# A change to a kernel

A Trainium2 kernel in raw Bass. Each change is traced through the code before it is run; then its result is given, and at the end why.

## The inputs

From the reference program:

~~~python
kernel_name = 'mk_conv_seq_d2_conv_nhwc512_r4_3c9ce2'
~~~

The reference program's inputs, by name, type and shape:

~~~text
x: float32 [4, 32, 32, 128]
L0_conv_attn_mask: float32 [16, 64, 64]
L0_conv_norm1_g: float32 [128]
L0_conv_norm1_b: float32 [128]
L0_conv_qkv_w: float32 [384, 128]
L0_conv_qkv_b: float32 [384]
L0_conv_proj_w: float32 [128, 128]
L0_conv_proj_b: float32 [128]
L0_conv_norm2_g: float32 [128]
L0_conv_norm2_b: float32 [128]
L0_conv_fc1_w: float32 [1024, 128]
L0_conv_fc1_b: float32 [1024]
L0_conv_fc2_w: float32 [128, 512]
L0_conv_fc2_b: float32 [128]
L1_conv_Wq: float32 [128, 16]
L1_conv_bq: float32 [16]
L1_conv_Wk: float32 [128, 16]
L1_conv_bk: float32 [16]
L1_conv_Wv: float32 [128, 128]
L1_conv_bv: float32 [128]
L1_conv_gamma: float32 [1]
~~~

## The kernel

This version passes the check below. Parts that the changes do not touch are left out, as marked.

~~~python
from contextlib import ExitStack
import concourse.bass as bass
import numpy as np
from concourse import mybir
F32 = mybir.dt.float32
F16 = mybir.dt.float16
BF16 = mybir.dt.bfloat16
ALU = mybir.AluOpType
ACT = mybir.ActivationFunctionType
AX = mybir.AxisListType
B, H, W, DIM = 4, 32, 32, 128
WIN, SHIFT = 8, 4
HEADS, HD = 16, 8
NWIN = (H // WIN) * (W // WIN)
WTOK = WIN * WIN
PAIRS = NWIN * B // 2
TOK = B * H * W
CHUNK = 512
CHUNKS = TOK // CHUNK
TPC = CHUNK // 128
# ... lines 21 to 23 left out
NB = H * W
# ... lines 25 to 28 left out
ROWS = 32
HP = HEADS // 2
MAXROW = 3 * HD
def at(start, size):
    return bass.ds(start, size)
def build(nc, t):
    ctx = ExitStack()
    with ctx:
        def sb(name, shape, dt=F32):
            return ctx.enter_context(nc.sbuf_tensor(name, shape, dt))
        def sem(name):
            return ctx.enter_context(nc.semaphore(name))
        qkv_w = sb("qkv_w", [128, 3 * DIM])
        qkv_b = sb("qkv_b", [33, 3 * DIM])
        g1b1 = sb("g1b1", [128, 4])
        w_scaled = sb("w_scaled", [128, 2 * HIDDEN])
        qkv_w16 = sb("qkv_w16", [128, 2, 3 * DIM], F16)
        qkv_b16 = sb("qkv_b16", [33, 3 * DIM], F16)
        sel33 = sb("sel33", [33, 128], F16)
        rope = sb("rope", [128, 2, 2, HD])
        ident = sb("ident", [128, 128])
        ident16 = sb("ident16", [128, 128], F16)
        identb = sb("identb", [128, 128], BF16)
        proj_w = sb("proj_w", [64, 2, DIM])
        proj_b = sb("proj_b", [128, DIM])
        fc1_w = sb("fc1_w", [128, 2 * HIDDEN])
        fc1_w16 = sb("fc1_w16", [128, 2, 2 * HIDDEN], F16)
        fc1_b = sb("fc1_b", [128, 2 * HBLK])
        fc1_bias = sb("fc1_bias", [128, 2 * HBLK])
        fc2_w = sb("fc2_w", [128, HBLK, DIM])
        fc2_ws = sb("fc2_ws", [128, HBLK, DIM])
        cols = sb("cols", [128, 4])
        fg_w = sb("fg_w", [128, 2, 64])
        fg_b = sb("fg_b", [64, 4])
        wv = sb("wv", [128, DIM])
        ln_const = sb("ln_const", [128, 3, TPC])
# ... lines 65 to 78 stand in the diff
        prep_dve = sem("prep_dve")
        prep_pe = sem("prep_pe")
        prep_pool = sem("prep_pool")
        ln_stats = sem("ln_stats")
        ln_pool = sem("ln_pool")
        ln_rstd = sem("ln_rstd")
        ln_norm = sem("ln_norm")
        ln_hi = sem("ln_hi")
# ... lines 87 to 93 stand in the diff
        r_done = sem("r_done")
        hi_done = sem("hi_done")
        lo_done = sem("lo_done")
# ... lines 97 to 99 left out
        s_done = sem("s_done")
# ... lines 101 to 103 left out
        t2_done = sem("t2_done")
        q2_ready = sem("q2_ready")
        st_done = sem("st_done")
# ... lines 107 to 109 left out
        pv_done = sem("pv_done")
        rec_done = sem("rec_done")
        norm_done = sem("norm_done")
        def wait(eng, s, value):
            if not isinstance(value, int) or value > 0:
                eng.wait_ge(s, value)
        N_LOADS = 20
        with ExitStack() as st:
            def tmp(name, shape, dt=F32):
                return st.enter_context(nc.sbuf_tensor(name, shape, dt))
# ... lines 120 to 129 left out
            with nc.Block() as block:
                @block.sync
                def _(sp):
                    for c in range(CHUNKS):
                        sp.dma_start(x_all[:, TPC * c:TPC * c + TPC, :],
                                     t["x"][:, TPC * c:TPC * c + TPC, :]).then_inc(x_loaded[c], 16)
                        if c == 0:
                            for dst, name in ((qkv_w, "qkv_w"), (qkv_b, "qkv_b"), (g1b1, "g1b1"), (ident16, "ident16"),
                                              (ident, "ident"), (sel33, "sel33")):
                                sp.dma_start(dst[:], t[name]).then_inc(loaded, 16)
                    for dst, name in ((rope, "rope"), (mask_f, "mask"), (identb, "identb"), (proj_w, "proj_w"),
                                      (proj_b, "proj_b"), (fc1_w, "fc1_w"), (fc1_b, "fc1_b"), (fc2_w, "fc2_w"),
                                      (cols, "cols"), (fg_w, "fg_w"), (fg_b, "fg_b"), (wv, "wv"), (ln_const, "ln_const"),
# ... lines 143 to 145 left out
                def _(dve):
                    def norm(c):
# ... lines 148 to 151 left out
                        for k in range(TPC):
                            last = dve.tensor_scalar(xn[:, c % 2, 128 * k:128 * k + 128], x_all[:, TPC * c + k, :],
                                                     rstd[:, c % 2, k:k + 1], nmr[:, c % 2, k:k + 1], ALU.mult, ALU.add)
# ... lines 155 to 161 stand in the diff
                            dve.wait_ge(x_loaded[c], 16)
                            if c >= 2:
                                dve.wait_ge(ln_rstd, c - 1)
# ... lines 165 to 171 left out
                        if 1 <= c <= CHUNKS:
# ... lines 173 to 176 left out
                    dve.tensor_scalar(w_scaled[:, 0:3 * DIM], qkv_w[:], g1b1[:, 0:1], WSCALE, ALU.mult, ALU.mult)\
                        .then_inc(prep_dve, 1)
                    dve.wait_ge(prep_dve, 1)
                    dve.tensor_copy(qkv_w16[:, 0, :], w_scaled[:, 0:3 * DIM]).then_inc(prep_dve, 1)
                    dve.wait_ge(prep_dve, 2)
                    dve.tensor_tensor(qkv_w16[:, 1, :], w_scaled[:, 0:3 * DIM], qkv_w16[:, 0, :], ALU.subtract)\
                        .then_inc(prep_dve, 1)
                    dve.wait_ge(prep_pe, 1)
                    dve.wait_ge(prep_dve, 3)
                    dve.tensor_tensor(w_scaled[0:33, 0:3 * DIM], ps[0:33, 2, 0:3 * DIM], qkv_b[:], ALU.add)\
                        .then_inc(prep_dve, 1)
                    dve.wait_ge(prep_dve, 4)
                    dve.tensor_scalar(qkv_b16[:], w_scaled[0:33, 0:3 * DIM], WSCALE, None, ALU.mult)\
                        .then_inc(prep_dve, 1)
                    dve.wait_ge(prep_dve, 5)
                    dve.scalar_tensor_tensor(out=qkv_b16[32:33, :], in0=w_scaled[32:33, 0:3 * DIM], scalar=WSCALE,
                                             in1=qkv_b16[32:33, :], op0=ALU.mult, op1=ALU.subtract)\
                        .then_inc(prep_dve, 1)
                    dve.wait_ge(prep_dve, 6)
                    dve.tensor_scalar(w_scaled[:], fc1_w[:], g1b1[:, 2:3], WSCALE, ALU.mult, ALU.mult)\
                        .then_inc(prep_dve, 1)
                    dve.wait_ge(prep_dve, 7)
                    dve.tensor_copy(fc1_w16[:, 0, :], w_scaled[:]).then_inc(prep_dve, 1)
                    dve.wait_ge(prep_dve, 8)
                    dve.tensor_tensor(fc1_w16[:, 1, :], w_scaled[:], fc1_w16[:, 0, :], ALU.subtract)\
                        .then_inc(prep_dve, 1)
                    dve.wait_ge(prep_pe, 2)
                    dve.tensor_tensor(fc1_bias[:], ps[:, 3, 0:2 * HBLK], fc1_b[:], ALU.add).then_inc(prep_dve, 1)
                    dve.wait_ge(prep_dve, 10)
                    dve.tensor_scalar(fc1_bias[:, 0:HBLK], fc1_bias[:, 0:HBLK], WSCALE, None, ALU.mult)\
                        .then_inc(prep_dve, 1)
                    dve.tensor_scalar(fc2_ws[:], fc2_w[:], 1.0 / WSCALE, None, ALU.mult).then_inc(prep_dve, 1)
                    m = mask_f[:]
                    dve.tensor_copy(mask16[:, 0], m).then_inc(prep_dve, 1)
                    dve.wait_ge(prep_dve, 13)
                    dve.tensor_tensor(mrest[:], m, mask16[:, 0], ALU.subtract).then_inc(prep_dve, 1)
                    dve.wait_ge(prep_dve, 14)
# ... lines 214 to 222 stand in the diff
                    for c in range(CHUNKS):
                        pool.wait_ge(ln_stats, 2 * c + 2)
                        if c >= 2:
# ... lines 226 to 235 left out
                            .then_inc(ln_rstd, 1)
                        pool.wait_ge(ln_hi, c + 1)
                        if c >= 2:
# ... lines 239 to 248 stand in the diff
                    for e in range(2):
                        pool.memset(v_hi[64 * e:64 * e + 64, :, :, e, :, HD:HD + 1], WSCALE).then_inc(prep_pool, 1)
                @block.scalar
                def _(act):
                    for c in range(CHUNKS):
# ... lines 254 to 259 left out
                def _(pe):
                    pe.wait_ge(loaded, 16 * N_LOADS)
                    for c in range(CHUNKS):
# ... lines 263 to 272 stand in the diff
                    for k in range(2 * HBLK):
                        last = pe.matmul(ps[:, 3, k:k + 1], fc1_w[:, 128 * k:128 * k + 128], g1b1[:, 3:4],
                                         start=True, stop=True)
                    last.then_inc(prep_pe, 1)
        with ExitStack() as st:
            def tmp(name, shape, dt=F32):
                return st.enter_context(nc.sbuf_tensor(name, shape, dt))
            ta = tmp("ta", [128, 2, 2, HEADS, HD])
            tb = tmp("tb", [128, 2, 2, HEADS, HD])
            rot = tmp("rot", [128, 2, 2, HEADS, HD])
            q_rows = tmp("q_rows", [128, 2, HEADS, ROWS], F16)
            k_rows = tmp("k_rows", [128, 2, HEADS, ROWS], F16)
            q_t = tmp("q_t", [128, 2, 4, 128], F16)
            k_t = tmp("k_t", [128, 2, 4, 4, 128], F16)
            q_t2 = tmp("q_t2", [128, 2, 4, 128], F16)
            mx = tmp("mx", [128, 2, HEADS])
            e_buf = tmp("e_buf", [128, 2, HEADS, WTOK])
            p_hi = tmp("p_hi", [128, 2, HEADS, WTOK], F16)
            p_lo = tmp("p_lo", [128, 2, HEADS, WTOK], F16)
            rec = tmp("rec", [128, 2, HP, 2])
# ... lines 293 to 298 stand in the diff
            FIRST, LAST = -2, PAIRS + 2
            LOOP_FROM, LOOP_TO = 4, PAIRS - 2
            def steps(eng, body):
                for n in range(FIRST, LOOP_FROM):
                    body(n, n // 2, n % 2)
                with eng.Fori(LOOP_FROM // 2, LOOP_TO // 2) as it:
                    for u in range(2):
                        body(it * 2 + u, it, u)
                for n in range(LOOP_TO, LAST + 1):
                    body(n, n // 2, n % 2)
            def valid(n, lag):
                return not isinstance(n, int) or 0 <= n - lag < PAIRS
            def turned_keys(copy, u, groups):
                for j in groups:
                    rows = slice(ROWS * j, ROWS * j + ROWS)
                    last = copy(k_t[rows, u, j], t1_ps[rows, 1])
                return last
            with nc.Block() as block:
# ... lines 317 to 364 stand in the diff
                        def keys(par):
# ... lines 366 to 382 stand in the diff
                            wait(pe, ka_ready, n + 1)
# ... lines 384 to 404 stand in the diff
                    dve.memset(q_rows[:], 0.0).then_inc(rows_set, 1)
                    dve.memset(k_rows[:], 0.0).then_inc(rows_set, 1)
                    dve.wait_ge(rows_set, 3)
                    dve.memset(k_rows[:, :, :, MAXROW:MAXROW + 2], MSCALE).then_inc(rows_set, 1)
# ... lines 409 to 415 stand in the diff
                                last = dve.tensor_tensor(dst[:, u], x,
                                                         rope[:, k].unsqueeze(2).broadcast_to([128, 2, HEADS, HD]), ALU.mult)
                            last.then_inc(rope_done, 1)
                        if valid(n, 0):
                            dve.wait_ge(s_done, n + 1)
                            dve.tensor_reduce(mx[:, u, :], ps[:, S_BANK:S_BANK + 2, :].rearrange("p b (h k) -> p (b h) k", h=8),
                                              AX.X, ALU.max).then_inc(max_done, 1)
                            dve.wait_ge(max_done, n + 1)
                            hi = q_rows[:, u, :, MAXROW]
                            lo = q_rows[:, u, :, MAXROW + 1]
                            dve.tensor_scalar(hi, mx[:, u, :], -1.0 / MSCALE, None, ALU.mult).then_inc(mhi_done, 1)
# ... lines 427 to 441 stand in the diff
                            turned_keys(dve.tensor_copy, v, (0, 1))
                            dve.tensor_copy(q_t[:, v], t1_ps[:, 0]).then_inc(qk_ready, 1)
                        if valid(n, 3):
                            i = n - 3
                            dve.wait_ge(pv_done, n - 2)
                            for r in range(2):
                                rows = slice(64 * r, 64 * r + 64)
                                last = dve.reciprocal(rec[rows, v], pv_ps[rows, :, :, r, HD])
                            last.then_inc(rec_done, 1)
                            dve.wait_ge(rec_done, n - 2)
                            for r in range(2):
                                rows = slice(64 * r, 64 * r + 64)
                                last = dve.tensor_tensor(
                                    a_all[rows, at(i, 1)].rearrange("p a e h d -> p h (a e) d"),
                                    pv_ps[rows, :, :, r, 0:HD],
                                    rec[rows, v].unsqueeze(3).broadcast_to([64, HP, 2, HD]), ALU.mult)
                            last.then_inc(norm_done, 1)
                    steps(dve, body)
                @block.scalar
                def _(act):
                    act.wait_ge(rows_set, 4)
                    act.wait_ge(prep_pool, 5)
                    def copy(out, in_):
# ... lines 465 to 477 stand in the diff
                            act.activation(e_buf[:, v], ps[:, ST_BANK:ST_BANK + 2, :].rearrange("p b (h q) -> p (b h) q", h=8),
                                           ACT.Exp).then_inc(exp_done, 1)
                        if valid(n, -1):
                            act.wait_ge(qk_ready, n + 2)
                            turned_keys(copy, v, (2, 3)).then_inc(ka_ready, 1)
# ... lines 483 to 488 stand in the diff
                                 rot[:, u, 0].unsqueeze(2).broadcast_to([128, HEADS, 2, HD]))
                            copy(k_rows[:, u].rearrange("p h (r d) -> p h r d", d=HD)[:, :, 0:3:2, :],
                                 rot[:, u, 1].unsqueeze(2).broadcast_to([128, HEADS, 2, HD])).then_inc(hi_done, 1)
                        if valid(n, 1):
                            act.wait_ge(exp_done, n)
                            wait(act, pv_done, n - 2)
                            copy(p_hi[:, v], e_buf[:, v]).then_inc(phi_done, 1)
                    steps(act, body)
                @block.gpsimd
                def _(pool):
                    pool.wait_ge(rows_set, 4)
                    def body(n, it, u):
                        v = 1 - u
                        if valid(n, -1):
                            pool.wait_ge(hi_done, n + 2)
                            pool.tensor_tensor(q_rows[:, v, :, 16:24], rot[:, v, 0], q_rows[:, v, :, 0:8], ALU.subtract)
                            pool.memset(q_rows[:, v, :, MAXROW:MAXROW + 2], 0.0)
                            pool.tensor_tensor(k_rows[:, v, :, 8:16], rot[:, v, 1], k_rows[:, v, :, 0:8], ALU.subtract)\
                                .then_inc(lo_done, 1)
                        if valid(n, -2):
                            pool.wait_ge(rope_done, n + 3)
                            wait(pool, hi_done, n + 1)
                            pool.tensor_tensor(
                                rot[:, u].rearrange("p a h (s d) -> p (a h) s d", s=2),
                                ta[:, u].rearrange("p a h (s d) -> p (a h) s d", s=2),
                                tb[:, u].rearrange("p a h (s d) -> p (a h) s d", s=2)[:, :, ::-1, :], ALU.add)\
                                .then_inc(r_done, 1)
                        if valid(n, 2):
                            pool.wait_ge(phi_done, n - 1)
                            pool.tensor_tensor(p_lo[:, u], e_buf[:, u], p_hi[:, u], ALU.subtract).then_inc(plo_done, 1)
# ... lines 519 to 543 left out
        with ExitStack() as st:
            def tmp(name, shape, dt=F32):
                return st.enter_context(nc.sbuf_tensor(name, shape, dt))
# ... lines 547 to 563 left out
            def steps(eng, body):
                body(0, 0, True, False)
                body(1, 1, True, True)
                with eng.Fori(1, CHUNKS // 2) as it:
                    for u in range(2):
                        body(it * 2 + u, u, True, True)
                body(CHUNKS, 0, False, True)
            with nc.Block() as block:
                @block.gpsimd
                def _(pool):
                    pool.wait_ge(norm_done, PAIRS)
                    def body(c, u, front, back):
                        if not front:
                            return
                        wait(pool, a_turned, c - 1)
                        pool.tensor_copy(a_s[:, u].rearrange("p t e d -> p (t e d)"),
                                         a_all[:, at(c * TPC, TPC)].rearrange("p t e h d -> p (t e h d)"))\
                            .then_inc(a_ready, 1)
                        wait(pool, x1_ready, c - 1)
                        pool.tensor_tensor(xb[:, u], x_all[:, at(c * TPC, TPC)],
                                           proj_b[:].unsqueeze(1).broadcast_to([128, TPC, DIM]), ALU.add).then_inc(xb_ready, 1)
                        pool.wait_ge(l2_stats, c * 2 + 2)
                        wait(pool, l2_norm, c - 1)
                        pool.tensor_tensor(veps[:, u, :], mv[:, u, :, 1], ln_const[:, 1, :], ALU.add).then_inc(l2_pool, 1)
                        pool.tensor_tensor(nmean[:, u, :], mv[:, u, :, 0], ln_const[:, 2, :], ALU.mult).then_inc(l2_pool, 1)
                        pool.wait_ge(l2_pool, c * 3 + 2)
                        pool.tensor_tensor(rstd[:, u, :], veps[:, u, :], ln_const[:, 0, :], ALU.pow).then_inc(l2_pool, 1)
                        pool.wait_ge(l2_pool, c * 3 + 3)
                        pool.tensor_tensor(nmr[:, u, :], nmean[:, u, :], rstd[:, u, :], ALU.mult).then_inc(l2_rstd, 1)
                        pool.wait_ge(l2_hi, c + 1)
                        wait(pool, l2_turned, c - 1)
                        pool.tensor_tensor(yl[:, u, :], yn[:, u, :], yh[:, u, :], ALU.subtract).then_inc(l2_lo, 1)
                    steps(pool, body)
                @block.tensor
                def _(pe):
                    pe.wait_ge(norm_done, PAIRS)
# ... lines 600 to 604 left out
                    def fc2(c, k):
                        pe.wait_ge(h_done, c * HBLK + k + 1)
                        pe.matmul(ps[:, 7, :], fc2_ws[:, k, :], hid[:, k % 2, :], start=(k == 0), stop=False,
                                  skip_group_check=True).then_inc(h_used, 1)
                    def body(c, u, front, back):
                        if front:
                            pe.wait_ge(a_ready, c + 1)
                            wait(pe, at_act, c)
                            wait(pe, at_dve, c)
                            for k in range(2 * TPC):
                                last = pe.matmul(ps[0:64, k // 4, 128 * (k % 4):128 * (k % 4) + 128],
                                                 a_s[:, u, k // 2, k % 2, :], ident[:], start=(k % 4 == 0), stop=True,
                                                 skip_group_check=True)
                            last.then_inc(a_turned, 1)
                        if back:
                            b = c - 1
                            v = 1 - u
                            for k in range(HBLK):
                                if k == 0:
                                    pe.wait_ge(l2_ready, b + 1)
                                wait(pe, silu_done, b * HBLK + (k - 1) if not isinstance(b, int) or b * HBLK + k > 1 else 0)
                                fc1(b, v, HBLK + k, 3 + 2 * (k % 2), gate_done)
                                wait(pe, h_done, b * HBLK + (k - 1) if not isinstance(b, int) or b * HBLK + k > 1 else 0)
                                fc1(b, v, k, 4 + 2 * (k % 2), up_done)
                                if k == 1:
                                    wait(pe, x2_done, b)
                                if k >= 1:
                                    fc2(b, k - 1)
                        if front:
                            pe.wait_ge(at_act, c + 1)
                            pe.wait_ge(at_dve, c + 1)
                            wait(pe, l2_ready, c)
                            for k in range(TPC):
                                for r in range(2):
                                    last = pe.matmul(ps[:, 2, 128 * k:128 * k + 128],
                                                     a_t[:, u, r, 2 * k:2 * k + 2, :],
                                                     proj_w[:, r, :], start=(k == 0 and r == 0), stop=(r == 1),
                                                     skip_group_check=True)
# ... lines 643 to 660 left out
                def _(dve):
                    def body(c, u, front, back):
                        if front:
                            dve.wait_ge(a_turned, c + 1)
                            wait(dve, prj_done, c - 1)
# ... lines 666 to 677 left out
                        if front:
                            dve.wait_ge(prj_done, c + 1)
                            dve.wait_ge(xb_ready, c + 1)
                            wait(dve, mlp_done, c - 1)
# ... lines 682 to 684 left out
                            wait(dve, l2_rstd, c - 1)
# ... lines 686 to 694 left out
                            wait(dve, l2_lo, c - 1)
# ... lines 696 to 704 left out
                def _(act):
                    def body(c, u, front, back):
                        if front:
                            act.wait_ge(a_turned, c + 1)
                            wait(act, prj_done, c - 1)
                            act.activation(a_t[:, u, :, TPC:2 * TPC, :],
                                           ps[0:64, 1, :].rearrange("p (k r q) -> p r k q", r=2, q=64), ACT.Copy).then_inc(at_act, 1)
                        if back:
                            b = c - 1
                            for k in range(HBLK):
                                act.wait_ge(gate_done, b * HBLK + k + 1)
                                if k >= 2 or not isinstance(b, int) or b > 0:
                                    act.wait_ge(h_done, b * HBLK + k - 1)
                                act.activation(sg[:, k % 2, :], ps[:, 3 + 2 * (k % 2), :], ACT.Silu,
                                               bias=fc1_bias[:, HBLK + k:HBLK + k + 1], scale=1.0 / WSCALE)\
                                    .then_inc(silu_done, 1)
                        if front:
                            act.wait_ge(l2_norm, c + 1)
                            wait(act, l2_turned, c - 1)
                            act.activation(yh[:, u, :], yn[:, u, :], ACT.Copy).then_inc(l2_hi, 1)
                        if back:
                            b = c - 1
                            act.wait_ge(mlp_done, b + 1)
                            act.activation(x2_all[:, :, at(b * 2, 2), :],
                                           ps[:, 7, :].rearrange("p (w b q) -> p b w q", w=2, b=B),
                                           ACT.Identity, bias=cols[:, 0:1], scale=1.0).then_inc(x2_done, 1)
                    steps(act, body)
        xs_ready = sem("xs_ready")
        fg_done = sem("fg_done")
# ... lines 734 to 740 stand in the diff
        mt_done = sem("mt_done")
        mrow_tmp = sem("mrow_tmp")
        mrow_ready = sem("mrow_ready")
# ... lines 744 to 754 left out
        with ExitStack() as st:
            def tmp(name, shape, dt=F32):
                return st.enter_context(nc.sbuf_tensor(name, shape, dt))
            xs = tmp("xs", [128, NB])
            fg = tmp("fg", [64, 2, NB])
            fgh = tmp("fgh", [64, 2, NB], F16)
            f_rows = tmp("f_rows", [128, NB], F16)
            g_rows = tmp("g_rows", [128, NB], F16)
            val = tmp("val", [128, BT, DIM])
# ... lines 764 to 774 left out
            with nc.Block() as block:
                @block.gpsimd
                def _(pool):
# ... lines 778 to 783 left out
                    pool.wait_ge(x2_done, CHUNKS)
                    pool.sem_inc(o_ready, 1)
                    def body(b, it, u):
                        pool.wait_ge(o_ready, b + 1)
                        pool.tensor_copy(xs[:], x2_all[:, at(b, 1)].rearrange("p a w q -> p (a w q)")).then_inc(xs_ready, 1)
                        for k in range(1, BT):
                            pool.wait_ge(exp4_done, b * BT + k + 1)
                            a = e4[:, 0, :] if False else None
                            pool.wait_ge(sum_done, b * BT + k)
                            pool.tensor_tensor(acc[:, k % 2, :], acc[:, (k + 1) % 2, :], e4[:, k % 3, :], ALU.add)\
                                .then_inc(sum_done, 1)
                    batches(pool, body)
                @block.tensor
                def _(pe):
                    pe.wait_ge(pads_set, 4)
                    def body(b, it, u):
                        pe.wait_ge(xs_ready, b + 1)
                        for k in range(2):
                            for n in range(2):
                                last = pe.matmul(ps[0:64, 2 * k + n, :], fg_w[:, k, :], xs[:, 512 * n:512 * n + 512],
                                                 start=True, stop=True)
                            last.then_inc(fg_done, 1)
                        for n in range(BT):
# ... lines 807 to 813 stand in the diff
                            if n >= 2:
                                pe.wait_ge(max4_done, b * BT + n - 1)
# ... lines 816 to 820 left out
                        for n in range(BT):
                            last = pe.matmul(ps[64:128, n // 4, 128 * (n % 4):128 * (n % 4) + 128],
                                             mx[:, n:n + 1].broadcast_to([128, 64]), ident[:], start=(n % 4 == 0),
                                             stop=True, skip_group_check=True)
# ... lines 825 to 849 left out
                def _(dve):
                    def body(b, it, u):
# ... lines 852 to 857 left out
                        for n in range(BT):
                            dve.wait_ge(s4_done, b * BT + n + 1)
                            dve.tensor_reduce(mx[:, n:n + 1],
                                              ps[:, 4 + 2 * (n % 2):6 + 2 * (n % 2), :].rearrange("p a b -> p (a b)"),
                                              AX.X, ALU.max).then_inc(max4_done, 1)
# ... lines 863 to 868 left out
                        dve.scalar_tensor_tensor(out=f_rows[96:97, :], in0=m96, scalar=-1.0 / MSCALE,
                                                 in1=mtmp[96:97, :], op0=ALU.mult, op1=ALU.subtract)\
# ... lines 871 to 880 left out
                        dve.tensor_scalar(rden[:], o4[:], cols[:, 2:3], cols[:, 1:2], ALU.add, ALU.mult)\
                            .then_inc(scaled_done, 1)
                        dve.wait_ge(scaled_done, b * 2 + 2)
                        dve.wait_ge(stored[u], it * 16 + 16)
                        dve.tensor_tensor(ob[:, u, :], rden[:], xs[:], ALU.add).then_inc(o_ready, 1)
                    batches(dve, body)
                @block.scalar
                def _(act):
                    def body(b, it, u):
                        for k in range(2):
# ... lines 891 to 897 stand in the diff
                            act.wait_ge(st4_done, b * BT + m + 1)
                            if m >= 3:
                                act.wait_ge(pv4_done, b * BT + m - 2)
                                act.wait_ge(sum_done, b * BT + m - 2)
                            act.activation(e4[:, m % 3, :], ps[:, 4 + 2 * (m % 2):6 + 2 * (m % 2), :]
                                           .rearrange("p a b -> p (a b)"), ACT.Exp).then_inc(exp4_done, 1)
                    batches(act, body)
                @block.sync
                def _(sp):
                    for u in range(2):
                        sp.sem_inc(stored[u], 16)
                    def body(b, it, u):
                        sp.wait_ge(o_ready, b + 2)
                        sp.dma_start(t["out"][at(b, 1)].rearrange("a p n -> (a p) n"), ob[:, u, :]).then_inc(stored[u], 16)
                    batches(sp, body)
                    for u in range(2):
                        sp.wait_ge(stored[u], 16 * (B // 2 + 1))
def _rope_tables():
    d1 = HD // 4
# ... lines 917 to 919 left out
    rows = np.broadcast_to(ang[:, None, :], (WIN, WIN, d1)).reshape(WTOK, d1)
    cols = np.broadcast_to(ang[None, :, :], (WIN, WIN, d1)).reshape(WTOK, d1)
# ... lines 922 to 926 left out
    both = np.stack([table * HD ** -0.5, table], 2)
    both = np.concatenate([both, both], 1)
# ... lines 929 to 945 left out
    both = np.stack([mask.transpose(1, 0, 2), mask.transpose(2, 0, 1)], 1)
# ... lines 947 to 986 left out
~~~

## The check

Each version is built for the chip and then run in the instruction-level simulator with its race detector on. The run must end, and the outputs must be finite and agree with the reference within bounds. A version can fail by a data race, a semaphore race, a deadlock, NaN or inf, wrong values, a read of memory that it has not written, or a refusal by the build. The simulator fills memory that was never written with NaN and refuses most reads of bytes that still belong to an earlier tile.

## Change 1, to the kernel above

~~~diff
--- before.py
+++ after.py
@@ -65,14 +65,14 @@
         ones = sb("ones", [128, 128])
         mask_f = sb("mask_f", [128, 2, NWIN, WTOK])
         mask16 = sb("mask16", [128, 3, 2, NWIN, WTOK], BF16)
-        mask_max = sb("mask_max", [128, 2, NWIN])
-        mask_any = sb("mask_any", [128, 2, NWIN])
+        mask_max = sb("mask_max", [128, 1])
+        mask_any = sb("mask_any", [128, 1])
         x_all = sb("x_all", [128, PAIRS, DIM])
         a_all = sb("a_all", [128, PAIRS, 2, HP, HD])
         until_mlp = ExitStack()
-        xn_all = until_mlp.enter_context(nc.sbuf_tensor("xn_all", [128, CHUNKS, 2, TPC, 128], F16))
-        v_hi = until_mlp.enter_context(nc.sbuf_tensor("v_hi", [128, PAIRS, HP, 2, 2, HD + 1], F16))
-        v_lo = until_mlp.enter_context(nc.sbuf_tensor("v_lo", [128, PAIRS, HP, 2, 2, HD + 1], F16))
+        xn_all = until_mlp.enter_context(nc.sbuf_tensor("xn_all", [128, PAIRS, 2, 128], F16))
+        v_hi = until_mlp.enter_context(nc.sbuf_tensor("v_hi", [128, 2, HP, 2, 2, HD + 1], F16))
+        v_lo = until_mlp.enter_context(nc.sbuf_tensor("v_lo", [128, 2, HP, 2, 2, HD + 1], F16))
         ps = ctx.enter_context(nc.psum_tensor("ps", [128, 8, 512], F32))
         loaded = sem("loaded")
         x_loaded = [sem(f"x_loaded{c}") for c in range(CHUNKS)]
@@ -87,7 +87,8 @@
         ln_lo = sem("ln_lo")
         ln_turned = sem("ln_turned")
         ln_ready = sem("ln_ready")
-        qkv_done = sem("qkv_done")
+        qk_done = sem("qk_done")
+        v_done = sem("v_done")
         rope_done = sem("rope_done")
         vhi_done = sem("vhi_done")
         vlo_done = sem("vlo_done")
@@ -155,7 +156,7 @@
                         last.then_inc(ln_norm, 1)
                     def ready(c):
                         dve.wait_ge(ln_turned, c + 1)
-                        dve.tensor_copy(xn_all[:, c].rearrange("p s t q -> p (s t q)"),
+                        dve.tensor_copy(xn_all[:, TPC * c:TPC * c + TPC].rearrange("p t s q -> p (t s q)"),
                                         ps[:, c % 2, :].bitcast(F16)).then_inc(ln_ready, 1)
                     for c in range(CHUNKS + 2):
                         if c < CHUNKS:
@@ -214,9 +215,9 @@
                     dve.tensor_copy(mask16[:, 1], mrest[:]).then_inc(prep_dve, 1)
                     dve.wait_ge(prep_dve, 15)
                     dve.tensor_tensor(mask16[:, 2], mrest[:], mask16[:, 1], ALU.subtract).then_inc(prep_dve, 1)
-                    for part in range(2):
-                        dve.tensor_reduce(mask_max[:, part, :], mask16[:, part, 0], AX.X, ALU.max,
-                                          apply_absolute_value=True).then_inc(prep_dve, 1)
+                    dve.wait_ge(prep_dve, 16)
+                    dve.tensor_reduce(mask_max[:], mask16[:, 1, 0].rearrange("p w k -> p (w k)"), AX.X, ALU.max,
+                                      apply_absolute_value=True).then_inc(prep_dve, 1)
                 @block.gpsimd
                 def _(pool):
                     pool.wait_ge(loaded, 16 * N_LOADS)
@@ -239,10 +240,9 @@
                             pool.wait_ge(ln_turned, c - 1)
                         pool.tensor_tensor(xl[:, c % 2, :], xn[:, c % 2, :], xh[:, c % 2, :], ALU.subtract)\
                             .then_inc(ln_lo, 1)
-                    pool.wait_ge(prep_dve, 18)
-                    pool.partition_all_reduce(mask_any[:].rearrange("p a w -> p (a w)"),
-                                              mask_max[:].rearrange("p a w -> p (a w)"), 128,
-                                              bass.bass_isa.ReduceOp.max).then_inc(prep_pool, 1)
+                    pool.wait_ge(prep_dve, 17)
+                    pool.partition_all_reduce(mask_any[:], mask_max[:], 128, bass.bass_isa.ReduceOp.max)\
+                        .then_inc(prep_pool, 1)
                     pool.memset(v_hi[:], 0.0).then_inc(prep_pool, 1)
                     pool.memset(v_lo[:], 0.0).then_inc(prep_pool, 1)
                     pool.wait_ge(prep_pool, 3)
@@ -263,10 +263,10 @@
                         pe.wait_ge(ln_lo, c + 1)
                         if c >= 2:
                             pe.wait_ge(ln_ready, c - 1)
-                        out = ps[:, c % 2, :].bitcast(F16).rearrange("p (s t q) -> p s t q", s=2, t=TPC)
+                        out = ps[:, c % 2, :].bitcast(F16).rearrange("p (t s q) -> p t s q", s=2, t=TPC)
                         for s, src in enumerate((xh, xl)):
                             for k in range(TPC):
-                                last = pe.transpose(out[:, s, k, :], src[:, c % 2, 128 * k:128 * k + 128], ident16[:])
+                                last = pe.transpose(out[:, k, s, :], src[:, c % 2, 128 * k:128 * k + 128], ident16[:])
                         last.then_inc(ln_turned, 1)
                     pe.matmul(ps[0:33, 2, 0:3 * DIM], g1b1[:, 1:2].broadcast_to([128, 33]), qkv_w[:], start=True,
                               stop=True).then_inc(prep_pe, 1)
@@ -293,6 +293,7 @@
             rows_set = st.enter_context(nc.semaphore("rows_set"))
             S_BANK, ST_BANK, QKV_BANK, T1_BANK, T2_BANK, PV_BANK = 0, 2, 4, 5, 6, 7
             qkv_ps = ps[:, QKV_BANK, :]
+            v_ps = ps[:, T2_BANK, 256:256 + DIM]
             t1_ps = ps[:, T1_BANK, :].bitcast(F16).rearrange("p (a c q) -> p a c q", a=2, c=4)
             t2_ps = ps[:, T2_BANK, 0:256].bitcast(F16).rearrange("p (c q) -> p c q", c=4)
             pv_ps = ps[:, PV_BANK, 0:HP * 4 * (HD + 1)].rearrange("p (h e r d) -> p h e r d", h=HP, e=2, r=2)
@@ -317,48 +318,33 @@
                 @block.tensor
                 def _(pe):
                     pe.wait_ge(ln_ready, CHUNKS)
-                    pe.wait_ge(prep_dve, 18)
+                    pe.wait_ge(prep_dve, 17)
                     pe.wait_ge(prep_pool, 5)
                     pe.wait_ge(rows_set, 4)
-                    def tokens(i, s):
-                        if isinstance(i, int):
-                            return xn_all[:, i // TPC, s, i % TPC, :]
-                        return xn_flat[:, at((i // TPC) * (2 * CHUNK) + (i % TPC) * 128 + s * CHUNK, 128)]
-                    xn_flat = xn_all[:].rearrange("p c s t q -> p (c s t q)")
-                    def project(i):
+                    def project(out, i, cols):
                         for n, (xs, ws) in enumerate(((0, 0), (0, 1), (1, 0))):
-                            pe.matmul(qkv_ps[:, 0:3 * DIM], tokens(i, xs), qkv_w16[:, ws, :], start=(n == 0), stop=False)
-                        pe.matmul(qkv_ps[:, 0:3 * DIM], sel33[:], qkv_b16[:], start=False, stop=True)\
-                            .then_inc(qkv_done, 1)
-                    def add_mask(bank, w, side, part):
-                        for b in range(2):
-                            mm = mask16[:, part, side, at(w, 1), :].broadcast_to([128, 8, WTOK])
-                            pe.matmul(ps[:, bank + b, :].rearrange("p (h k) -> p h k", h=8), identb[:], mm,
-                                      start=False, stop=False, skip_group_check=True)
-                    def any_part(part, w):
-                        return pe.value_load(mask_any[0:1, part, at(w, 1)].bitcast(mybir.dt.int32))
-                    def scores(bank, left, right, w, side):
-                        def heads(hs):
-                            for h in hs:
-                                for e in range(2):
-                                    last = pe.matmul(
-                                        ps[64 * e:64 * e + 64, bank + h // 8, WTOK * (h % 8):WTOK * (h % 8) + WTOK],
-                                        left(h, e), right(h, e), start=(h % 8 == 0), stop=(h >= HEADS - 2),
-                                        skip_group_check=True)
-                            return last
-                        heads(range(HEADS - 2))
-                        with pe.If(any_part(0, w) > 0):
-                            add_mask(bank, w, side, 0)
-                            with pe.If(any_part(1, w) > 0):
-                                add_mask(bank, w, side, 1)
-                                add_mask(bank, w, side, 2)
-                        return heads(range(HEADS - 2, HEADS))
+                            pe.matmul(out, xn_all[:, at(i, 1), xs, :].rearrange("p a q -> p (a q)"),
+                                      qkv_w16[:, ws, cols], start=(n == 0), stop=False, skip_group_check=True)
+                        return pe.matmul(out, sel33[:], qkv_b16[:, cols], start=False, stop=True,
+                                         skip_group_check=True)
+                    def scores(bank, left, right, w, side, parts):
+                        for part in range(parts):
+                            for b in range(2):
+                                mm = mask16[:, part, side, at(w, 1), :].broadcast_to([128, 8, WTOK])
+                                pe.matmul(ps[:, bank + b, :].rearrange("p (h k) -> p h k", h=8), identb[:], mm,
+                                          start=(part == 0), stop=False, skip_group_check=True)
+                        for h in range(HEADS):
+                            for e in range(2):
+                                last = pe.matmul(
+                                    ps[64 * e:64 * e + 64, bank + h // 8, WTOK * (h % 8):WTOK * (h % 8) + WTOK],
+                                    left(h, e), right(h, e), start=False, stop=True, skip_group_check=True)
+                        return last
                     def turn(out, rows):
                         for c in range(4):
                             last = pe.transpose(out[:, c, :], rows[:, 4 * c:4 * c + 4, :].rearrange("p h r -> p (h r)"),
                                                 ident16[:])
                         return last
-                    def body(n, it, u):
+                    def body(n, it, u, parts):
                         v = 1 - u
                         def queries(buf, par):
                             return lambda h, e: buf[:, par, h // 4, 64 * e:64 * e + 64]
@@ -366,17 +352,16 @@
                             return lambda h, e: k_t[:, par, h % 4, h // 4, 64 * e:64 * e + 64]
                         if valid(n, -2):
                             wait(pe, rope_done, n + 2)
-                            wait(pe, vlo_done, n + 2)
-                            project(n + 2)
+                            project(qkv_ps[:, 0:2 * DIM], n + 2, slice(0, 2 * DIM)).then_inc(qk_done, 1)
                         if valid(n, 0):
                             wait(pe, qk_ready, n + 1)
                             wait(pe, ka_ready, n + 1)
                             wait(pe, max_done, n)
-                            scores(S_BANK, queries(q_t, u), keys(u), it, 0).then_inc(s_done, 1)
+                            scores(S_BANK, queries(q_t, u), keys(u), it, 0, parts).then_inc(s_done, 1)
                         if valid(n, 1):
                             wait(pe, q2_ready, n)
                             wait(pe, exp_done, n - 1)
-                            scores(ST_BANK, keys(v), queries(q_t2, v), it if u else it - 1, 1).then_inc(st_done, 1)
+                            scores(ST_BANK, keys(v), queries(q_t2, v), it if u else it - 1, 1, parts).then_inc(st_done, 1)
                         if valid(n, -1):
                             wait(pe, lo_done, n + 2)
                             wait(pe, qk_ready, n + 1)
@@ -384,21 +369,28 @@
                             turn(t1_ps[:, 0], q_rows[:, v])
                             turn(t1_ps[:, 1], k_rows[:, v]).then_inc(t1_done, 1)
                         if valid(n, 3):
-                            i = n - 3
                             wait(pe, plo_done, n - 2)
                             wait(pe, norm_done, n - 3)
                             for hp in range(HP):
                                 out = pv_ps[:, hp].rearrange("p e r d -> p (e r d)")
                                 for k, (p, w) in enumerate(((p_hi, v_hi), (p_hi, v_lo), (p_lo, v_hi))):
                                     last = pe.matmul(out, p[:, v, 2 * hp:2 * hp + 2, :].rearrange("p h q -> p (h q)"),
-                                                     w[:, at(i, 1), hp].rearrange("p a e r d -> p (a e r d)"),
+                                                     w[:, v, hp].rearrange("p e r d -> p (e r d)"),
                                                      start=(k == 0 and hp == 0), stop=(k == 2), skip_group_check=True)
                             last.then_inc(pv_done, 1)
+                        if valid(n, 1):
+                            wait(pe, vlo_done, n - 1)
+                            wait(pe, q2_ready, n)
+                            project(v_ps, n - 1, slice(2 * DIM, 3 * DIM)).then_inc(v_done, 1)
                         if valid(n, 0):
                             wait(pe, mlo_done, n + 1)
                             wait(pe, q2_ready, n)
                             turn(t2_ps, q_rows[:, u]).then_inc(t2_done, 1)
-                    steps(pe, body)
+                    rest = pe.value_load(mask_any[0:1, 0:1].bitcast(mybir.dt.int32))
+                    with pe.If(rest > 0):
+                        steps(pe, lambda n, it, u: body(n, it, u, 3))
+                    with pe.If(rest < 1):
+                        steps(pe, lambda n, it, u: body(n, it, u, 1))
                 @block.vector
                 def _(dve):
                     dve.memset(k_t[:].bitcast(F32), 0.0).then_inc(rows_set, 1)
@@ -409,7 +401,7 @@
                     def body(n, it, u):
                         v = 1 - u
                         if valid(n, -2):
-                            dve.wait_ge(qkv_done, n + 3)
+                            dve.wait_ge(qk_done, n + 3)
                             wait(dve, r_done, n + 1)
                             x = qkv_ps[:, 0:2 * DIM].rearrange("p (a h d) -> p a h d", a=2, h=HEADS)
                             for dst, k in ((ta, 0), (tb, 1)):
@@ -427,15 +419,13 @@
                             dve.wait_ge(mhi_done, n + 1)
                             dve.scalar_tensor_tensor(out=lo, in0=mx[:, u, :], scalar=-1.0 / MSCALE, in1=hi,
                                                      op0=ALU.mult, op1=ALU.subtract).then_inc(mlo_done, 1)
-                        if valid(n, -2):
-                            dve.wait_ge(vhi_done, n + 3)
+                        if valid(n, 2):
+                            dve.wait_ge(vhi_done, n - 1)
                             for e in range(2):
                                 rows = slice(64 * e, 64 * e + 64)
                                 last = dve.tensor_tensor(
-                                    v_lo[rows, at(n + 2, 1), :, e, :, 0:HD].rearrange("p a h r d -> p (a h) r d"),
-                                    qkv_ps[rows, 2 * DIM:3 * DIM].rearrange("p (h r d) -> p h r d", r=2, d=HD),
-                                    v_hi[rows, at(n + 2, 1), :, e, :, 0:HD].rearrange("p a h r d -> p (a h) r d"),
-                                    ALU.subtract)
+                                    v_lo[rows, u, :, e, :, 0:HD], v_ps[rows, :].rearrange("p (h r d) -> p h r d", r=2, d=HD),
+                                    v_hi[rows, u, :, e, :, 0:HD], ALU.subtract)
                             last.then_inc(vlo_done, 1)
                         if valid(n, -1):
                             dve.wait_ge(t1_done, n + 2)
@@ -465,13 +455,6 @@
                         return act.activation(out, in_, ACT.Copy)
                     def body(n, it, u):
                         v = 1 - u
-                        if valid(n, -2):
-                            act.wait_ge(rope_done, n + 3)
-                            for e in range(2):
-                                rows = slice(64 * e, 64 * e + 64)
-                                last = copy(v_hi[rows, at(n + 2, 1), :, e, :, 0:HD].rearrange("p a h r d -> p (a h) r d"),
-                                            qkv_ps[rows, 2 * DIM:3 * DIM].rearrange("p (h r d) -> p h r d", r=2, d=HD))
-                            last.then_inc(vhi_done, 1)
                         if valid(n, 1):
                             act.wait_ge(st_done, n)
                             wait(act, plo_done, n - 2)
@@ -483,6 +466,14 @@
                         if valid(n, 0):
                             act.wait_ge(t2_done, n + 1)
                             copy(q_t2[:, u], t2_ps).then_inc(q2_ready, 1)
+                        if valid(n, 1):
+                            act.wait_ge(v_done, n)
+                            wait(act, pv_done, n - 2)
+                            for e in range(2):
+                                rows = slice(64 * e, 64 * e + 64)
+                                last = copy(v_hi[rows, v, :, e, :, 0:HD],
+                                            v_ps[rows, :].rearrange("p (h r d) -> p h r d", r=2, d=HD))
+                            last.then_inc(vhi_done, 1)
                         if valid(n, -2):
                             act.wait_ge(r_done, n + 3)
                             copy(q_rows[:, u, :, 0:16].rearrange("p h (r d) -> p h r d", r=2),
@@ -734,7 +725,7 @@
         fg_f32 = sem("fg_f32")
         fg_hi = sem("fg_hi")
         fg_ready = sem("fg_ready")
-        v_done = sem("v_done")
+        v4_done = sem("v4_done")
         v_ready = sem("v_ready")
         s4_done = sem("s4_done")
         max4_done = sem("max4_done")
@@ -807,7 +798,7 @@
                             last = pe.matmul(ps[:, 4 + n // 4, 128 * (n % 4):128 * (n % 4) + 128],
                                              xs[:, 128 * n:128 * n + 128], wv[:], start=(n % 4 == 0), stop=True,
                                              skip_group_check=True)
-                        last.then_inc(v_done, 1)
+                        last.then_inc(v4_done, 1)
                         pe.wait_ge(v_ready, b + 1)
                         pe.wait_ge(fg_ready, b * 2 + 2)
                         for n in range(BT):
@@ -891,7 +882,7 @@
                             act.wait_ge(fg_done, b * 2 + k + 1)
                             act.activation(fg[:, k, :], ps[0:64, 2 * k:2 * k + 2, :].rearrange("p a b -> p (a b)"),
                                            ACT.Identity, bias=fg_b[:, k:k + 1], scale=1.0).then_inc(fg_f32, 1)
-                        act.wait_ge(v_done, b + 1)
+                        act.wait_ge(v4_done, b + 1)
                         act.activation(val[:].rearrange("p n d -> p (n d)"), ps[:, 4:6, :].rearrange("p a b -> p (a b)"),
                                        ACT.Copy).then_inc(v_ready, 1)
                         for m in range(BT):
~~~

### Trace

1. The hunks, in order.
 - `mask_max` and `mask_any` shrink to `[128, 1]`. `xn_all` becomes `[128, PAIRS, 2, 128]`. `v_hi` and `v_lo` go from `PAIRS` slots to 2.
 - `qkv_done` splits into `qk_done` and `v_done`. The later block's `v_done` becomes `v4_done`.
 - The `ready` copy and the preamble transposes use layout `t s q`.
 - One mask reduction replaces two, and the `prep_dve` waits drop from 18 to 17.
 - `v_ps` is new, at bank 6 columns 256..383.
 - PE: `project` splits, the mask matmuls come first with `start`, the v projection moves to step n for pair n-1, and the body is emitted under two `pe.If`.
 - DVE: rope waits `qk_done`, and v_lo moves to `valid(n, 2)`.
 - ACT: v_hi moves to `valid(n, 1)`.

2. Shapes. PAIRS = 16*4/2 = 32, CHUNKS = 8, TPC = 4, so 8*4 = 32 slots. Chunk c copies slots 4c..4c+3, which is 4*2*128 = 1024 fp16, exactly one 2 KiB bank. The transposes write `out[:, k, s, :]` from the same split, 128 contiguous elements each, so every 2-byte pair is one aligned word. `project` reads `xn_all[:, at(i, 1), xs, :]`, which is pair i and half xs. The layouts agree.

3. The `prep_dve` count: qkv weights 1-3, biases 4-6, fc1 weights 7-9, fc1_bias 10-11, fc2_ws 12, mask16 and mrest 13-16, the reduction 17. Pool and PE both wait for 17. The reduction reads `mask16[:, 1, 0]`, written at count 15 and behind `wait_ge(prep_dve, 16)`. Pool still makes 1 + 2 + 2 = 5 increments of `prep_pool`, and the `e` memsets index the 2-slot `v_hi` correctly.

4. Does choosing 1 or 3 parts lose a mask part? `rest` holds the bits of max|part 1|. If part 1 is zero everywhere, the remainder rounds to zero in bf16, so part 2 is negligible. Part 0 is now always added. An absolute maximum of zero has bits 0, so `rest < 1` holds, and any positive float has bits above 0. Exactly one branch runs, and each makes the same increments. `value_load` stands behind `prep_pool` 5.

5. Accumulation bits in `scores`. `start=(part == 0)` is given once per bank, with a 128-partition, 512-column output. It overwrites the whole bank and sets all its bits. The heads with `start=False` then add. The Trainium skill's PSUM page says a matmul without `first_mm` adds where the bit is set, so the sum is mask plus score. The waits on `max_done` and `exp_done` still precede the first write.

6. Bank 4. The `vlo_done` wait before `project` is gone. Only DVE's rope now reads bank 4, and `wait(pe, rope_done, n + 2)` covers it. ACT's removed `rope_done` wait is implied by `r_done`, which pool raises only after `rope_done`. DVE's removed `vhi_done` wait also held it behind ACT's step n-1. The k_t and q_t writes are still behind `t1_done`, and the q_rows writes behind `s_done`, whose chain contains `lo_done` and `hi_done`.

7. Can bank 6 collide? It holds t2 (columns 0..255) and v. In step n PE projects v after `vlo_done` n-1 and `q2_ready` n, then turns t2 (`t2_done` n+1). ACT reads t2 after `t2_done` n+1, and only then v after `v_done` n. The PE turn is therefore over before ACT reads v. DVE reads that v in step n+1 after `vhi_done` n. PE's next write in the bank is the projection of step n+1, which waits `vlo_done` n. ACT's next t2 read needs `t2_done` n+2, which PE issues after that projection. At n = 0 there is a t2 turn only. At n = 32 there is a projection only, behind `q2_ready` 32. No two engines meet in the bank.

8. Bits in bank 6. The four v matmuls are consecutive on PE, and the projection's `start` clears bits only after ACT has taken t2. The later transposes clear bits, not data, so v stays readable.

9. Two-slot WAR. At step n ACT writes `v_hi[v]` for pair n-1. The last PE reader was pair n-3, and `wait(act, pv_done, n - 2)` covers it. The last DVE reader of that slot was pair n-3 as well, covered through `v_done` n, which follows `vlo_done` n-1. DVE writes `v_lo[u]` for pair n-2 behind `vhi_done` n-1, and ACT had waited `pv_done` n-3 before that, so pair n-4 is finished.

10. Does PV read v_lo too early? PV at step n uses pair n-3, so it needs `vlo_done` n-2. The projection of step n-1 waited exactly that. At n = 3 the projection of step 2 waited 1, and at n = 10 that of step 9 waited 8. At n = 34 the needed value is 32, but step 33 has no projection, so PE's last such wait was 31 at step 32. The remaining wait is `norm_done` 31. DVE raises it in step 33, whose body does `valid(n, 2)` (v_lo of pair 31) before `valid(n, 3)` (norm of pair 30). VectorE's queue is strict FIFO. That order alone does not make data visible to a next DVE op with no wait between, but here PE waits on the increment of the later norm. Between v_lo and norm, DVE also takes the `pv_done` and `rec_done` waits, with reciprocals completed between them. The edge is indirect but present.

11. Deadlock. PE's projection at step n needs DVE step n as far as v_lo. That needs `s_done` n+1 and `mlo`, earlier in the same step, and `vhi_done` n-1 from ACT step n-1. ACT step n-1 needs `t2_done` n, `v_done` n-1 and `pv_done` n-3, all from PE step n-1. `lo_done` n+2 at PE step n needs ACT's hi copy of step n-1, also behind step n-1 signals only. At n = 1 the counts are 0 and `q2_ready` 1, which ACT step 0 gives. At n = 32 the wait is `vlo_done` 31, from DVE step 32. No cycle.

12. Operand rules. The v_lo op has one PSUM and one SBUF input, both on the same 64 rows. ACT reads PSUM and writes fp16 to SBUF. The Fori covers n = 4..29, so `at(n + 2, 1)` reaches 31. SBUF use shrinks. A loop nested in `pe.If` on a live register is new here, but both constructs were already used on this queue.

13. Weighing. No fault was found. The riskiest access is PV at step 34 reading v_lo of pair 31, held by `wait(pe, norm_done, n - 3)`. Next is bank 6, held by `wait(pe, vlo_done, n - 1)`. The remaining doubt is how the builder takes two long branches with loops inside. The forecast is a pass.

Verdict before the run: it passes the check (chance of passing: 77 in 100).

### Result

The version passed the check.

## Why change 1 passed

A near version failed with a data race:

~~~text
PsumBankConflict: PSUM bank conflict (core 0): Activation READ(ps) and the earlier PE WRITE(ps) both use PSUM bank 6, partitions 0-31, and nothing orders them: the earlier instruction is PE instruction #226 and engine Activation is only synchronized with PE instructions through #223.
Prior Instruction I-1885 :  PE Matmult out=[dt.float32@ps_set+3328:[[4096, 128], [1, 128]]] in=[dt.float16@qkv_w16_set+256:[[768, 128], [1, 128]], dt.float16@xn_all_set+128:[[8192, 128], [1, 128]]] start_tensor_calc=False stop_tensor_calc=False tile_size=(128, 128) tile_position=(0, 0) 
[cut]
~~~

From that version to this one:

~~~diff
--- before.py
+++ after.py
@@ -379,12 +379,12 @@
                                                      start=(k == 0 and hp == 0), stop=(k == 2), skip_group_check=True)
                             last.then_inc(pv_done, 1)
+                        if valid(n, 1):
+                            wait(pe, vlo_done, n - 1)
+                            wait(pe, q2_ready, n)
+                            project(v_ps, n - 1, slice(2 * DIM, 3 * DIM)).then_inc(v_done, 1)
                         if valid(n, 0):
                             wait(pe, mlo_done, n + 1)
                             wait(pe, q2_ready, n)
                             turn(t2_ps, q_rows[:, u]).then_inc(t2_done, 1)
-                        if valid(n, 1):
-                            wait(pe, vlo_done, n - 1)
-                            wait(pe, q2_ready, n)
-                            project(v_ps, n - 1, slice(2 * DIM, 3 * DIM)).then_inc(v_done, 1)
                     rest = pe.value_load(mask_any[0:1, 0:1].bitcast(mybir.dt.int32))
                     with pe.If(rest > 0):
~~~

The risky place is PSUM bank 6, shared by `t2_ps` and the new `v_ps`. PE writes both and ACT reads both; DVE reads v. The Trainium skill's PSUM page gives the rule: two engines must not access one bank and quadrant at once, even at different addresses.

Here each step projects v first and turns t2 second. ACT's `act.wait_ge(t2_done, n + 1)` therefore also covers the projection, since the TensorE page states that matmuls complete in program order. PE writes bank 6 again only at the next step's projection. That waits `q2_ready` for ACT's t2 read and `vlo_done`, which is behind `vhi_done`, for the two v reads.

The near version put `project(v_ps, ...)` after the turn. Its `wait(pe, q2_ready, n)` covered only the previous step's copy, so ACT could copy t2 while PE was still projecting.

The message fits. 3328 is 6*512+256, the start of `v_ps`. `xn_all` offset 128 is pair 0's second half, so #226 is the third projection matmul, in step 1. ACT is synchronized through #223, three instructions earlier: likely the last transpose behind `t2_done`. The ACT read is then likely `copy(q_t2[:, u], t2_ps)`; the cut message does not print it.

The trace in hindsight. Step 7 decided it: it orders the projection before the turn, has ACT read t2 "and only then v", and notes that the next t2 read needs a `t2_done` "which PE issues after that projection". The near version breaks just that.

Recounted: `prep_dve` reaches 17 and `prep_pool` 5. At n = 34 PV needs `vlo_done` 32, while PE's last direct wait was 31, so step 10's indirect edge through `norm_done` 31 is what remains. The pass settles that edge for the checker, and step 13's doubt about loops inside two branches for the build. Neither was run on a chip here.

To carry over. When a new PSUM region shares a bank with an existing one, check that every write to the bank either precedes the increment its readers wait for or itself waits for their reads, since a wait on an earlier write leaves later writes to that bank unordered.
